# A change to a kernel

A Trainium2 kernel in raw Bass. Each change is traced through the code before it is run; then its result is given, and at the end why.

## The reference

~~~python
import numpy as np
import jax
import jax.numpy as jnp
def _softmax(x, axis=-1):
    return jax.nn.softmax(x, axis=axis)
def _gelu(x):
    return jax.nn.gelu(x, approximate=True)
def _silu(x):
    return jax.nn.silu(x)
def _sigmoid(x):
    return jax.nn.sigmoid(x)
def _layernorm(x, axis=-1, eps=1e-05):
    m = jnp.mean(x, axis=axis, keepdims=True)
    v = jnp.var(x, axis=axis, keepdims=True)
    return (x - m) / jnp.sqrt(v + eps)
def _scatter_add(tgt, idx, src, axis=0):
    return tgt.at[idx].add(src)
def _segment_sum(src, seg, n):
    return jax.ops.segment_sum(src, seg, n)
kernel_name = 'mk_adaln_d1_jaxref_r4_66eb12'
def setup_inputs(seed: int=0):
    np.random.seed(seed)
    _w = jnp.asarray
    def _L0_attn_setup():
        import jax, jax.numpy as jnp
        import numpy as np
        D_MODEL = 256
        N_HEADS = 16
        TOP_FACTOR = 5
        key = jax.random.key(seed)
        ks = jax.random.split(key, 9)
        B, L, D = (2, 1024, D_MODEL)
        s = 0.02
        return {'x': jax.random.normal(ks[0], (B, L, D), dtype=jnp.float32), 'Wq': jax.random.normal(ks[1], (D, D), dtype=jnp.float32) * s, 'bq': jnp.zeros((D,), dtype=jnp.float32), 'Wk': jax.random.normal(ks[2], (D, D), dtype=jnp.float32) * s, 'bk': jnp.zeros((D,), dtype=jnp.float32), 'Wv': jax.random.normal(ks[3], (D, D), dtype=jnp.float32) * s, 'bv': jnp.zeros((D,), dtype=jnp.float32), 'Wo': jax.random.normal(ks[4], (D, D), dtype=jnp.float32) * s, 'bo': jnp.zeros((D,), dtype=jnp.float32)}
    _L0_attn_in = _L0_attn_setup()
    def _L0_ffn_setup():
        import jax, jax.numpy as jnp
        import numpy as np
        H, F, E, TOPK = (256, 1024, 8, 2)
        B, S = (4, 256)
        key = jax.random.key(seed)
        ks = jax.random.split(key, 7)
        s_h = 1.0 / np.sqrt(H)
        s_f = 1.0 / np.sqrt(F)
        return {'x': jax.random.normal(ks[0], (B, S, H), dtype=jnp.float32), 'router_w': jax.random.uniform(ks[1], (H, E), jnp.float32, -s_h, s_h), 'router_b': jax.random.uniform(ks[2], (E,), jnp.float32, -s_h, s_h), 'w1': jax.random.uniform(ks[3], (E, H, F), jnp.float32, -s_h, s_h), 'b1': jax.random.uniform(ks[4], (E, F), jnp.float32, -s_h, s_h), 'w2': jax.random.uniform(ks[5], (E, F, H), jnp.float32, -s_f, s_f), 'b2': jax.random.uniform(ks[6], (E, H), jnp.float32, -s_f, s_f)}
    _L0_ffn_in = _L0_ffn_setup()
    _L0_c = _w((lambda *s: np.random.randn(*s).astype(np.float32) * 0.05)(2, 256))
    _L0_wmod = _w((lambda *s: np.random.randn(*s).astype(np.float32) * 0.05)(256, 6 * 256) * 256 ** (-0.5))
    _d = {'L0_attn_x': _L0_attn_in['x'], 'L0_attn_Wq': _L0_attn_in['Wq'], 'L0_attn_bq': _L0_attn_in['bq'], 'L0_attn_Wk': _L0_attn_in['Wk'], 'L0_attn_bk': _L0_attn_in['bk'], 'L0_attn_Wv': _L0_attn_in['Wv'], 'L0_attn_bv': _L0_attn_in['bv'], 'L0_attn_Wo': _L0_attn_in['Wo'], 'L0_attn_bo': _L0_attn_in['bo'], 'L0_ffn_router_w': _L0_ffn_in['router_w'], 'L0_ffn_router_b': _L0_ffn_in['router_b'], 'L0_ffn_w1': _L0_ffn_in['w1'], 'L0_ffn_b1': _L0_ffn_in['b1'], 'L0_ffn_w2': _L0_ffn_in['w2'], 'L0_ffn_b2': _L0_ffn_in['b2'], 'L0_c': _L0_c, 'L0_wmod': _L0_wmod}
    _x0 = _d['L0_attn_x']
    _d['L0_attn_x'] = jax.random.normal(jax.random.fold_in(jax.random.key(seed), 1), (2, 2048, 256), dtype=_x0.dtype)
    del _x0
    return _d
def reference(L0_attn_x, L0_attn_Wq, L0_attn_bq, L0_attn_Wk, L0_attn_bk, L0_attn_Wv, L0_attn_bv, L0_attn_Wo, L0_attn_bo, L0_ffn_router_w, L0_ffn_router_b, L0_ffn_w1, L0_ffn_b1, L0_ffn_w2, L0_ffn_b2, L0_c, L0_wmod):
    def _L0_attn_ref(x, Wq, bq, Wk, bk, Wv, bv, Wo, bo):
        import jax, jax.numpy as jnp
        import numpy as np
        D_MODEL = 256
        N_HEADS = 16
        TOP_FACTOR = 5
        B, L, D = x.shape
        H = N_HEADS
        hd = D // H
        BH = B * H
        top_u = max(1, L // TOP_FACTOR)
        def proj(W, b):
            y = x @ W.T + b
            return y.reshape(B, L, H, hd).transpose(0, 2, 1, 3).reshape(BH, L, hd)
        Q = proj(Wq, bq)
        K = proj(Wk, bk)
        V = proj(Wv, bv)
        query_norms = jnp.linalg.norm(Q, axis=2)
        _, top_idx = jax.lax.top_k(query_norms, top_u)
        Q_sel = jnp.take_along_axis(Q, top_idx[:, :, None], axis=1)
        scale = 1.0 / hd ** 0.5
        scores = jnp.einsum('bud,bld->bul', Q_sel, K) * scale
        attn = jax.nn.softmax(scores, axis=-1)
        out_sel = jnp.einsum('bul,bld->bud', attn, V)
        out_full = jnp.zeros((BH, L, hd), dtype=x.dtype)
        out_full = out_full.at[jnp.arange(BH)[:, None], top_idx].set(out_sel)
        out = out_full.reshape(B, H, L, hd).transpose(0, 2, 1, 3).reshape(B, L, D)
        return out @ Wo.T + bo
    def _L0_ffn_ref(x, router_w, router_b, w1, b1, w2, b2):
        import jax, jax.numpy as jnp
        import numpy as np
        H, F, E, TOPK = (256, 1024, 8, 2)
        B, S = (4, 256)
        bsz, seq, hid = x.shape
        xf = x.reshape(-1, hid)
        T = xf.shape[0]
        logits = xf @ router_w + router_b
        probs = jax.nn.softmax(logits, axis=-1)
        topk_w, topk_i = jax.lax.top_k(probs, TOPK)
        topk_w = topk_w / jnp.sum(topk_w, axis=-1, keepdims=True)
        gates = jnp.zeros((T, E), dtype=x.dtype)
        gates = gates.at[jnp.arange(T)[:, None], topk_i].set(topk_w)
        h = jax.nn.relu(jnp.einsum('th,ehf->tef', xf, w1) + b1)
        y = jnp.einsum('tef,efh->teh', h, w2) + b2
        out = jnp.einsum('te,teh->th', gates, y)
        return out.reshape(bsz, seq, hid)
    x = L0_attn_x
    mod = (_silu(L0_c) @ L0_wmod).reshape(L0_c.shape[0], 6, 1, -1)
    sa, ca, ga, sb, cb, gb = (mod[:, 0], mod[:, 1], mod[:, 2], mod[:, 3], mod[:, 4], mod[:, 5])
    ga = (2 * (ga >= 0) - 1) * jnp.maximum(jnp.abs(ga), 0.25)
    gb = (2 * (gb >= 0) - 1) * jnp.maximum(jnp.abs(gb), 0.25)
    h = _layernorm(x, axis=-1) * (1 + ca) + sa
    x = x + ga * _L0_attn_ref(h, L0_attn_Wq, L0_attn_bq, L0_attn_Wk, L0_attn_bk, L0_attn_Wv, L0_attn_bv, L0_attn_Wo, L0_attn_bo)
    h = _layernorm(x, axis=-1) * (1 + cb) + sb
    x = x + gb * _L0_ffn_ref(h, L0_ffn_router_w, L0_ffn_router_b, L0_ffn_w1, L0_ffn_b1, L0_ffn_w2, L0_ffn_b2)
    return x
_drawn_inputs = setup_inputs
def setup_inputs(seed=0):
    import zlib
    import numpy as np
    out = dict(_drawn_inputs(seed))
    spreads = {'L0_attn_bq': (0.0, 0.8),
     'L0_attn_bk': (0.0, 2.0),
     'L0_attn_bv': (0.0, 0.8),
     'L0_attn_bo': (0.0, 0.321)}
    factors = {'L0_attn_Wq': 8.0,
     'L0_attn_Wk': 8.0,
     'L0_attn_Wv': 8.0,
     'L0_attn_Wo': 8.0,
     'L0_ffn_router_b': 6.604,
     'L0_ffn_b1': 26.458,
     'L0_ffn_b2': 8.0}
    for name, (base, spread) in spreads.items():
        noise = np.random.default_rng([zlib.crc32(name.encode()), seed]).standard_normal(out[name].shape)
        drawn = base * np.exp(spread * noise) if base else spread * noise
        out[name] = jnp.asarray(drawn.astype(out[name].dtype))
    for name, factor in factors.items():
        out[name] = (out[name] * factor).astype(out[name].dtype)
    return out
~~~

## The kernel

This version passes the check below. Parts that the changes do not touch are left out, as marked.

~~~python
from contextlib import ExitStack
import concourse.bass as bass
from concourse import mybir
F32 = mybir.dt.float32
BF16 = mybir.dt.bfloat16
F16 = mybir.dt.float16
I32 = mybir.dt.int32
U32 = mybir.dt.uint32
ALU = mybir.AluOpType
ACT = mybir.ActivationFunctionType
AX = mybir.AxisListType.X
P = 128
B, L, D = 2, 2048, 256
# ... lines 14 to 17 left out
NT = B * TPB
KD = D // P
# ... lines 20 to 34 left out
E, F, TOPK = 8, 1024, 2
FB = F // P
MT = 256
SUB = MT // P
TILES = NT * P * TOPK // MT + E - 1
COLS = TILES * SUB
ROWS = B * L
HW = D + TOPK
WSCALE = 256.0
def wait(eng, sem, value):
    if isinstance(value, int) and value <= 0:
        return
    eng.wait_ge(sem, value)
def places(nc, own, block):
# ... lines 49 to 52 left out
    def sem(name):
        sems.append(nc.alloc_semaphore(f"{block}_{name}"))
        return sems[-1]
    own.callback(clear)
    return (lambda name, shape, dt: own.enter_context(nc.sbuf_tensor(f"{block}_{name}", shape, dt)),
            lambda name, shape, dt: own.enter_context(nc.psum_tensor(f"{block}_{name}", shape, dt)),
            sem)
def pipeline(eng, stages, trips=NT):
# ... lines 61 to 79 left out
    def __init__(self, eng, sem, base=0):
        self.eng, self.sem, self.base, self.n = eng, sem, base, 0
# ... lines 82 to 85 left out
def setup_block(nc, ctx, io, cst):
    with ExitStack() as own:
        sb, ps, sem = places(nc, own, "setup")
# ... lines 89 to 111 left out
        with nc.Block() as block:
            @block.sync
            def _(sp):
                with nc.allow_non_contiguous_dma(reason="512 elements of the conditioning vector"):
                    for k in range(KD):
                        sp.dma_start(c_in[:, k * B:(k + 1) * B], io["c"][:, k * P:(k + 1) * P].rearrange("b p -> p b")).then_inc(c_here, 16)
                sp.dma_start(wmod[:, :, 0:2 * D], wv[:, :, 0:2 * D]).then_inc(scale_here, 16)
                sp.dma_start(x[:, 0:4, :], xv[:, 0:4, :]).then_inc(cst["x_here"][0], 16)
                sp.dma_start(wmod[:, :, 2 * D:6 * D], wv[:, :, 2 * D:6 * D]).then_inc(cst["rows_here"], 16)
                for i in range(1, 8):
                    sp.dma_start(x[:, 4 * i:4 * i + 4, :], xv[:, 4 * i:4 * i + 4, :]).then_inc(cst["x_here"][i], 16)
            @block.scalar
            def _(act):
                for i, w in enumerate(("Wq", "Wv", "Wk")):
                    act.dma_start(wnat[:, i, :, :], io[w].rearrange("(m p) i -> p m i", p=P)).then_inc(w_here[i], 16)
                for i, b in enumerate(("bq", "bv")):
                    act.dma_start(bias[:, i * D:(i + 1) * D], io[b].rearrange("(a n) -> a n", a=1).broadcast_to([P, D])).then_inc(bias_here, 16)
                with nc.allow_non_contiguous_dma(reason="256 elements of the bias of K"):
                    act.dma_start(bkt[:, :], io["bk"].rearrange("(k p) -> p k", p=P)).then_inc(bias_here, 16)
                act.wait_ge(c_here, 16 * KD)
                act.activation(c_exp[:, :], c_in[:, :], ACT.Exp, scale=-1.0).then_inc(exp_done, 1)
                for i in range(3):
                    act.wait_ge(wt_ps, i + 1)
                    act.activation(wt[:, :, i * D:(i + 1) * D], p_w[i][:, :].rearrange("p (k n) -> p k n", k=KD), ACT.Copy).then_inc(wt_done, 1)
            @block.gpsimd
            def _(pool):
                pool.memset(cst["zero"][:, :], 0.0)
                step = Chain(pool, g_step)
                pool.memset(cst["eps"][:, :], EPS).then_inc(const_done, 1)
                step(pool.memset(cst["ident"][:, :], 0.0))
                pool.affine_select(out=cst["ident"][:, :], in_=cst["ident"][:, :], compare_op=ALU.not_equal, fill=1.0,
                                   base=0, pattern=[[-1, P]], channel_multiplier=1).then_inc(const_done, 1)
                step(pool.memset(cst["identb"][:, :], 0.0))
                pool.affine_select(out=cst["identb"][:, :], in_=cst["identb"][:, :], compare_op=ALU.not_equal, fill=1.0,
                                   base=0, pattern=[[-1, P]], channel_multiplier=1).then_inc(const_done, 1)
            @block.tensor
            def _(pe):
# ... lines 149 to 175 left out
            def _(dve):
# ... lines 177 to 199 left out
def project_block(nc, ctx, io, cst):
    with ExitStack() as own:
        sb, ps, sem = places(nc, own, "project")
# ... lines 203 to 225 left out
        h_done, h_ps, ht_done = sem("h_done"), sem("h_ps"), sem("ht_done")
        qv_ps, y_done, v_done, part0_done, sq_done = sem("qv_ps"), sem("y_done"), sem("v_done"), sem("part0_done"), sem("sq_done")
# ... lines 228 to 240 left out
        with nc.Block() as block:
            @block.sync
            def _(sp):
                def save_q(t):
                    sp.wait_ge(part2_done, t + 1)
                    sp.dma_start(q3v[t], q3[t % 8][:, :, :, :].rearrange("p h r d -> p (h r d)")).then_inc(q_saved[t % 8], 16)
                def save_k(j):
                    b, l0 = divmod(j * 512, L)
                    for oc in range(KD):
                        sp.wait_ge(kpart2_done, KD * j + oc + 1)
                        for r in range(PARTS):
                            n0 = b * H + oc * (P // HD)
                            sp.dma_start(io["k3_d"][n0:n0 + P // HD, r, :, l0:l0 + 512], k3[j % 2][oc][:, r, :]).then_inc(k_saved[j % 2], 16)
                unrolled([None, None, None, None, None, None, None, None, save_q, None, None, last_of_block(save_k)])
                for i in range(8):
                    sp.wait_ge(q_saved[i], 16 * NT // 8)
                for i in range(2):
                    sp.wait_ge(k_saved[i], 16 * KD * PARTS * NB // 2)
            @block.vector
            def _(dve):
                def stats(j):
                    dve.wait_ge(cst["x_here"][j], 16)
# ... lines 263 to 272 left out
                def norm(t):
                    j, i = divmod(t, BLK)
                    wait(dve, h_ps, t - R + 1)
                    dve.wait_ge(rstd_done, j + 1)
                    dve.tensor_scalar(h[t % R][:, :], x[:, t, :], mv[j % 2][:, i, 0:1], rstd[j % 2][:, i:i + 1], ALU.subtract, ALU.mult).then_inc(h_done, 1)
# ... lines 278 to 281 left out
                def evacuate(t):
# ... lines 283 to 286 left out
                    dve.tensor_tensor(y[t % R][:, :], p_qv[t % 2][:, 0:D], biasb[:, b, 0:D], ALU.add).then_inc(y_done, 1)
# ... lines 288 to 304 left out
            def _(pool):
                def heads(a):
                    return a[:, :].rearrange("p (h d) -> p h d", h=H)
                def second(t):
                    pool.wait_ge(part0_done, t + 1)
                    wait(pool, part2_done, t - R + 1)
                    pool.tensor_tensor(heads(rest[t % R]), heads(y[t % R]), q3[t % 8][:, :, 1, :], ALU.subtract).then_inc(rest_done, 1)
                def third(t):
                    pool.wait_ge(part1_done, t + 1)
                    pool.tensor_tensor(q3[t % 8][:, :, 3, :], heads(rest[t % R]), q3[t % 8][:, :, 2, :], ALU.subtract).then_inc(part2_done, 1)
                def second_k(j):
                    for oc in range(KD):
# ... lines 317 to 319 left out
                        pool.tensor_tensor(krest[oc][:, :], yk[oc][:, :], k3[j % 2][oc][:, 0, :], ALU.subtract).then_inc(krest_done, 1)
                def third_k(j):
                    for oc in range(KD):
                        pool.wait_ge(kpart1_done, KD * j + oc + 1)
                        pool.tensor_tensor(k3[j % 2][oc][:, 2, :], krest[oc][:, :], k3[j % 2][oc][:, 1, :], ALU.subtract).then_inc(kpart2_done, 1)
                unrolled([None, None, None, None, None, second, third, last_of_block(second_k), None, last_of_block(third_k)])
            @block.scalar
            def _(act):
# ... lines 328 to 331 left out
                def copy_ht(t):
                    act.wait_ge(h_ps, t + 1)
                    wait(act, qv_ps, t - 2 * BLK + 1)
                    wait(act, k_ps, KD * (t // BLK - 1))
                    act.activation(ht[t // BLK % 2][:, :, t % BLK, :], p_h[t % 2][:, 0:D].rearrange("p (k n) -> p k n", k=KD), ACT.Copy).then_inc(ht_done, 1)
                    if t % BLK == 0 and t // BLK + 1 < NB:
                        deviation(t // BLK + 1)
                def first(t):
                    act.wait_ge(y_done, t + 1)
                    wait(act, q_saved[t % 8], 16 * (t // 8))
                    act.activation(q3[t % 8][:, :, 0:2, :], y[t % R][:, :].rearrange("p (h d) -> p h d", h=H).unsqueeze(2).broadcast_to([P, H, 2, HD]), ACT.Copy).then_inc(part0_done, 1)
# ... lines 343 to 365 left out
            def _(pe):
# ... lines 367 to 396 left out
def select_block(nc, ctx, io, cst):
    with ExitStack() as own:
        sb, ps, sem = places(nc, own, "select")
# ... lines 400 to 418 left out
        before = sb("before", [P, P], F16)
# ... lines 420 to 445 left out
        with nc.Block() as block:
            @block.sync
            def _(sp):
                for c in range(CLEARS):
                    sp.dma_start(attn[c], cst["zero"][:, 0:W].unsqueeze(1).broadcast_to([P, NT // CLEARS, W])).then_inc(cleared, 16)
                sp.dma_start(io["mod_d"], cst["mod"][:, :, :]).then_inc(mod_saved, 16)
                sp.dma_start(io["q3_d"][B * L * H:, :], cst["zero"][:, 0:HELD * HD // 2].bitcast(BF16)).then_inc(mod_saved, 16)
                sp.wait_ge(mod_saved, 32)
                sp.wait_ge(cleared, 16 * CLEARS)
            @block.gpsimd
            def _(pool):
# ... lines 457 to 484 left out
            def _(pe):
# ... lines 486 to 488 left out
                                     cst["ident"][:, :], start=True, stop=True, tile_position=(0, N * s))
# ... lines 490 to 513 left out
            def _(dve):
# ... lines 515 to 593 left out
def attend_block(nc, ctx, io, cst):
    with ExitStack() as own:
        sb, ps, sem = places(nc, own, "attend")
# ... lines 597 to 637 left out
        def steps(eng, run):
            for c in range(U):
                run(c, c)
            with eng.Fori(1, N // U - 1) as i:
                for c in range(U):
                    run(U * i + c, c)
            for c in range(U):
                run(N - U + c, c)
        def has(n):
            return not isinstance(n, int) or 0 <= n < N
        with nc.Block() as block:
            @block.sync
            def _(sp):
                def load_k(n, u):
                    wait(sp, b_ps, TPB * (n - U + 1))
                    rows = io["k3_d"][bass.ds(n, 1)].rearrange("a r d l -> (a r d) l")
                    for at, count in STACK_K:
                        sp.dma_start(kt[u][at * HD:(at + count) * HD, :], rows[0:count * HD, :]).then_inc(k_here[u], 16)
                steps(sp, load_k)
            @block.gpsimd
            def _(pool):
                def gather(n):
                    wait(pool, q_ps, n - U + 1)
                    for c in range(FULL):
                        pool.indirect_dma_start(out=qsel[n % U][:, c, :], out_offset=None, in_=io["q3_d"],
                                                in_offset=bass.IndirectOffsetOnAxis(ap=cst["idx"][:, n, c:c + 1], axis=0)).then_inc(q_here[n % U], 16)
                def gather_tails(g):
                    wait(pool, q_ps, GH * g)
                    pool.indirect_dma_start(out=qtail[:, :], out_offset=None, in_=io["q3_d"],
                                            in_offset=bass.IndirectOffsetOnAxis(ap=cst["tidx"][:, g:g + 1], axis=0)).then_inc(tail_here, 16)
# ... lines 668 to 710 left out
            def _(dve):
# ... lines 712 to 765 left out
            def _(act):
                def queries(n, u):
                    act.wait_ge(q_ps, n + 1)
                    wait(act, b_ps, TPB * (n - U + 1))
                    act.activation(qt[u][0:KR, 0:TOP], q_bank[0:KR, 0:TOP], ACT.Copy).then_inc(q_done, 1)
                def max_rows(n, u):
                    act.wait_ge(mrow_ps, n + 1)
                    act.activation(qt[u][KR:KR + 3, 0:TOP], p_mb[KR:KR + 3, 0:TOP], ACT.Copy).then_inc(mrow_done, 1)
# ... lines 774 to 777 left out
                def products(n):
                    act.wait_ge(pv_ps, GRP * (n + 1))
                    wait(act, out_ps, n)
                    act.activation(pvs[:, :], p_o[:, 0:TOP], ACT.Copy).then_inc(pvs_done, 1)
# ... lines 782 to 796 left out
            def _(pe):
# ... lines 798 to 882 left out
                def run(n, u):
                    pe.wait_ge(mrow_done, n + 1)
                    for j in range(TPB):
# ... lines 886 to 903 left out
                        if has(n + 1) and j == 13:
# ... lines 905 to 907 left out
                steps(pe, run)
                values(N - 1, U - 1, GRP - 1)
                results(N - 1, U - 1)
def route_block(nc, ctx, io, cst):
    with ExitStack() as own:
        logit = own.enter_context(nc.sbuf_tensor("logit", [P, NT, E], F32))
        tiles = ExitStack()
# ... lines 915 to 920 stand in the diff
        rw = sb("rw", [P, KD, E], F32)
        rb = sb("rb", [P, E], F32)
# ... lines 923 to 940 left out
        row = lambda b, j: mod[:, bass.ds(b, 1), j * D:(j + 1) * D].rearrange("p a d -> p (a d)")
# ... lines 942 to 945 left out
        at_ps, at_done, y_ps, xb_done, x2_done, x2_saved = sem("at_ps"), sem("at_done"), sem("y_ps"), sem("xb_done"), sem("x2_done"), [sem(f"x2_saved{i}") for i in range(4)]
        mv_done, sd_done, xn_done, h2_done, h2_ps, h2t_done = sem("mv_done"), sem("sd_done"), sem("xn_done"), sem("h2_done"), sem("h2_ps"), sem("h2t_done")
        stats_turn = sem("stats_turn")
        l_ps, l_done, g_step, whi_done, wlo_done = sem("l_ps"), sem("l_done"), sem("g_step"), sem("whi_done"), sem("wlo_done")
        wt_ps, wt_done, res_step, norm_step = sem("wt_ps"), sem("wt_done"), sem("res_step"), sem("norm_step")
        attn = io["attn_d"][0:B * L * H, :].rearrange("(t p h) d -> t p (h d)", p=P, h=H)
        xv = io["x"].rearrange("b (t p) d -> (b t) p d", p=P)
        x2v = io["acc_d"][0:ROWS, :].rearrange("(t p) d -> t p d", p=P)
        h2v = io["h2_d"].rearrange("(t p) w -> t p w", p=P)[:, :, 0:D]
        h2_saved, spare_saved = [sem(f"h2_saved{i}") for i in range(4)], sem("spare_saved")
        w1v = io["w1"].rearrange("e (k p) f -> p e k f", p=P)
        w2v = io["w2"].rearrange("e (s b p) n -> p e s b n", p=P, s=2)
        def piece(c):
            return wraw[c][:, :] if c < 2 else wraw[c][:, :].rearrange("p (b n) -> p b n", n=D)
        def wpart(e, c, part):
            if c < 2:
                return cst["w1"][:, bass.ds(e, 1), c, part, :].rearrange("p a f -> p (a f)")
            return cst["w2"][:, bass.ds(e, 1), (c - 2) * FB // 2:(c - 1) * FB // 2, part, :].rearrange("p a b n -> p (a b) n")
        with nc.Block() as block:
            @block.sync
            def _(sp):
# ... lines 967 to 974 left out
                def load(t, c):
                    wait(sp, at_ps, t - 3)
                    sp.dma_start(ain[c][:, :], attn[bass.ds(t, 1)].rearrange("a p d -> (a p) d")).then_inc(ain_here[c], 16)
                    wait(sp, x2_done, t - 3)
                    sp.dma_start(xin[c][:, :], xv[bass.ds(t, 1)].rearrange("a p d -> (a p) d")).then_inc(xin_here[c], 16)
                    e = t // 4
                    wait(sp, wlo_done, t - 3)
                    if c < 2:
                        src = w1v[:, bass.ds(e, 1), c, :]
                        dst = wraw[c][:, :].rearrange("p (a f) -> p a f", a=1)
                    else:
                        src = w2v[:, bass.ds(e, 1), c - 2, :, :].rearrange("p a b n -> p (a b) n")
                        dst = wraw[c][:, :].rearrange("p (b n) -> p b n", n=D)
                    sp.dma_start(dst, src).then_inc(w_here[c], 16)
                def save(t, c):
# ... lines 990 to 997 stand in the diff
                sp.wait_ge(spare_saved, 16 * SUB)
                for c in range(4):
                    sp.wait_ge(h2_saved[c], 16 * NT // 4)
                    sp.wait_ge(x2_saved[c], 16 * NT // 4)
            @block.tensor
            def _(pe):
                pe.wait_ge(const_here, 16 * (6 + E))
                for k in range(KD):
                    for m in range(KD):
                        pe.transpose(p_t[0][:, k * D + m * P:k * D + (m + 1) * P], wo[:, m, k * P:(k + 1) * P], cst["ident"][:, :])
                pe.transpose(p_t[1][:, 0:E * FB], b1n[:, :], cst["ident"][0:E * FB, 0:E * FB]).then_inc(wt_ps, 1)
                pe.wait_ge(wt_done, 1 + B)
                def turn(t, c):
                    pe.wait_ge(ain_here[c], 16 * (t // 4 + 1))
                    wait(pe, at_done, t - 1)
                    for k in range(KD):
                        last = pe.transpose(p_t[c % 2][:, k * P:(k + 1) * P], ain[c][:, k * P:(k + 1) * P], cst["ident"][:, :])
                    last.then_inc(at_ps, 1)
                def project(t, c):
# ... lines 1017 to 1020 left out
                    last.then_inc(y_ps, 1)
                def turn_h(t, c):
                    pe.wait_ge(h2_done, t + 1)
# ... lines 1024 to 1035 left out
            def _(act):
                act.wait_ge(wt_ps, 1)
                act.activation(cst["b1t"][:, :], p_t[1][:, 0:E * FB], ACT.Copy).then_inc(wt_done, 1)
                def copy_at(t, c):
                    act.wait_ge(at_ps, t + 1)
                    wait(act, y_ps, t - 1)
                    act.activation(at[c % 2][:, :], p_t[c % 2][:, 0:D], ACT.Copy).then_inc(at_done, 1)
                    act.wait_ge(w_here[c], 16 * (t // 4 + 1))
                    e = t // 4
                    act.activation(wpart(e, c, 0), piece(c), ACT.Copy, scale=WSCALE).then_inc(whi_done, 1)
                def deviation(t, c):
# ... lines 1047 to 1053 stand in the diff
                pipeline(act, [copy_at, None, deviation, None, None, copy_h])
            @block.gpsimd
            def _(pool):
# ... lines 1057 to 1060 left out
                def bias(t, c):
                    pool.wait_ge(xin_here[c], 16 * (t // 4 + 1))
                    pool.tensor_tensor(xin[c][:, :], xin[c][:, :], boga[:, bass.ds(t // TPB, 1), :].rearrange("p a d -> p (a d)"), ALU.add).then_inc(xb_done, 1)
# ... lines 1064 to 1070 stand in the diff
                pipeline(pool, [bias, None, None, None, modulate])
            @block.vector
            def _(dve):
# ... lines 1074 to 1078 left out
                def residual(t, c):
                    one = Chain(dve, res_step, t)
                    dve.wait_ge(y_ps, t + 1)
# ... lines 1082 to 1087 left out
                    dve.sem_inc(stats_turn, 1)
                    dve.bn_aggr(mv[c][:, :], st[:, :]).then_inc(mv_done, 1)
                def cut(t, c):
                    dve.wait_ge(whi_done, t + 1)
                    dve.scalar_tensor_tensor(out=wpart(t // 4, c, 1), in0=piece(c), scalar=WSCALE, in1=wpart(t // 4, c, 0),
                                             op0=ALU.mult, op1=ALU.subtract).then_inc(wlo_done, 1)
                def normal(t, c):
                    one = Chain(dve, norm_step, t)
                    dve.wait_ge(sd_done, t + 1)
# ... lines 1097 to 1106 stand in the diff
            SH = [P, NT, E]
            rev, w, l2, posn = sb("rev", SH, F32), sb("w", SH, F32), sb("l2", SH, F32), sb("posn", SH, F32)
            oh = [sb(f"oh{i}", SH, F32) for i in range(2)]
            m = [sb(f"m{i}", [P, NT], F32) for i in range(2)]
            wm = sb("wm", [P, NT], F32)
            both = sb("both", SH, BF16)
            upper, full = sb("upper", [P, P], BF16), sb("full", [P, P], BF16)
            keep, te, incl, excl = (sb(x_, [P, E, NT], F32) for x_ in ("keepf", "te", "incl", "excl"))
            ci = sb("ci", [P, E], I32)
# ... lines 1116 to 1131 left out
            hot_done, id_ps, gate_done, gate_saved = sem("hot_done"), sem("id_ps"), sem("gate_done"), sem("gate_saved")
            gate = sb("gate", [P, NT, TOPK], F32)
            pm = ps("p_rank", [P, 512], F32)
            const_done, g_step, v_step, both_done = sem("const_done"), sem("g_step"), sem("v_step"), sem("both_done")
# ... lines 1136 to 1145 left out
            with nc.Block() as block:
                @block.gpsimd
                def _(pool):
                    step = Chain(pool, g_step)
                    pool.iota(rev[:, :, :], [[0, NT], [-1, E]], base=E, channel_multiplier=0, allow_small_or_imprecise_dtypes=True)
                    pool.iota(jt[:, :, :], [[1, TILES], [0, E]], base=0, channel_multiplier=0, allow_small_or_imprecise_dtypes=True)
                    pool.iota(ramp[:, :], [[1, P]], base=0, channel_multiplier=0, allow_small_or_imprecise_dtypes=True)
                    pool.iota(idle[:, :].rearrange("p (t s) -> p t s", s=SUB), [[0, TILES], [P, SUB]], base=ROWS, channel_multiplier=1, allow_small_or_imprecise_dtypes=True)
                    pool.iota(code[:, :, :, 0], [[0, NT], [0, TOPK]], base=0, channel_multiplier=1, allow_small_or_imprecise_dtypes=True)
                    pool.iota(code[:, :, :, 1], [[1, NT], [NT, TOPK]], base=1, channel_multiplier=0, allow_small_or_imprecise_dtypes=True)
                    pool.memset(full[:, :], 1.0)
                    pool.memset(onesE[:, :], 1.0)
                    step(pool.memset(keep[:, :, :], 1.0))
                    step(pool.memset(keep[:, :, 0], 0.0))
                    step(pool.memset(upper[:, :], 0.0))
                    pool.affine_select(out=upper[:, :], in_=upper[:, :], compare_op=ALU.is_ge, fill=1.0, base=0,
                                       pattern=[[-1, P]], channel_multiplier=1).then_inc(const_done, 1)
                @block.sync
# ... lines 1164 to 1170 stand in the diff
                    act.wait_ge(dl_done, 1)
                    act.activation(ex[:, :], dl[:, :], ACT.Exp).then_inc(ex_done, 1)
                @block.tensor
                def _(pe):
                    pe.wait_ge(const_done, 1)
                    pe.wait_ge(both_done, 1)
                    flat = both[:, :, :].rearrange("p t e -> p (t e)")
                    pe.matmul(pm[:, 0:NT * E], upper[:, :], flat, start=True, stop=True)
                    pe.matmul(pm[:, NT * E:2 * NT * E], full[:, :], flat, start=True, stop=True).then_inc(rank_ps, 1)
                    def place(t, c):
                        pe.wait_ge(hot_done, t + 1)
                        first, final = isinstance(t, int) and t == 0, isinstance(t, int) and t == NT - 1
                        for k in range(TOPK):
                            last = pe.matmul(p_id[:, 0:2 * COLS], lane1[c][:, k, :], col1[c][:, k, :],
                                             start=(first and k == 0), stop=(final and k == TOPK - 1))
                        last.then_inc(id_ps, 1)
                    quads(pe, place)
                @block.vector
                def _(dve):
# ... lines 1190 to 1202 left out
                    dve.tensor_tensor(both[:, :, :], oh[0][:, :, :], oh[1][:, :, :], ALU.add).then_inc(both_done, 1)
                    dve.tensor_tensor(dl[:, :], m[1][:, :], m[0][:, :], ALU.subtract).then_inc(dl_done, 1)
# ... lines 1205 to 1228 left out
                    dve.reciprocal(gate[:, :, 0], slot[:, :]).then_inc(gate_done, 1)
                    dve.wait_ge(gate_done, 1)
                    dve.tensor_tensor(gate[:, :, 1], ex[:, :], gate[:, :, 0], ALU.mult).then_inc(gate_done, 1)
# ... lines 1232 to 1245 left out
                    pick = cst["pick"]
# ... lines 1247 to 1251 left out
                    step(dve.tensor_scalar(cst["batch"][:, 1, :], gef[:, :], float(L), None, ALU.is_ge))
                    step(dve.tensor_scalar(cst["batch"][:, 0, :], gef[:, :], float(L), None, ALU.is_lt))
# ... lines 1254 to 1259 left out
                    step(dve.tensor_scalar(cst["expert"][:, :], et[:, :], float(E - 1), None, ALU.min))
def expert_block(nc, ctx, io, cst):
# ... lines 1262 to 1270 stand in the diff
        ys = [sb(f"ys{i}", [P, SUB, D], F32) for i in range(2)]
        both = [sb(f"both{i}", [P, SUB, TOPK], F32) for i in range(2)]
# ... lines 1273 to 1284 stand in the diff
        take_done, turn = sem("take_done"), sem("turn")
        both_done, gate_done, gbp_done, gbr_done, sum_done = sem("both_done"), sem("gate_done"), sem("gbp_done"), sem("gbr_done"), sem("sum_done")
        gb = lambda b: cst["mod2"][:, b, 3 * D:4 * D]
        def expert_of(eng, j):
            return eng.value_load(cst["expert"][0:1, bass.ds(j, 1)], min_val=0, max_val=E - 1)
        def steps(eng, body):
            for j in range(3):
                body(j, j % 2)
            with eng.Fori(1, TILES // 2 - 1) as i:
                body(2 * i + 1, 1)
                body(2 * i + 2, 0)
            for j in (TILES - 2, TILES - 1):
                body(j, j % 2)
        def has(j):
# ... lines 1299 to 1309 stand in the diff
                        pool.indirect_dma_start(out=xs[u][:, s, :], out_offset=None, in_=io["h2_d"],
                                                in_offset=bass.IndirectOffsetOnAxis(ap=take[u][:, s:s + 1], axis=0)).then_inc(x_here[u], 16)
                def scatter(j, u):
                    pool.wait_ge(y_done, SUB * (j + 1))
                    wait(pool, y_saved[1 - u], 16 * SUB * ((j + u) // 2))
                    pool.sem_inc(turn, 1)
                    for s in range(SUB):
                        pool.indirect_dma_start(out=io["acc_d"], out_offset=bass.IndirectOffsetOnAxis(ap=drop[u][:, s:s + 1], axis=0),
# ... lines 1318 to 1320 left out
                def body(j, u):
                    if has(j + 2):
                        gather(j + 2, u)
                    if has(j - 1):
                        scatter(j - 1, 1 - u)
                steps(pool, body)
                scatter(TILES - 1, 0)
                pool.wait_ge(y_saved[0], 16 * SUB * ((TILES + 1) // 2))
# ... lines 1329 to 1353 stand in the diff
                    s, half = divmod(g, 2)
                    if half == 0:
                        wait(pe, y_done, SUB * j + s - SUB + 1)
                        if s == 0:
                            pe.wait_ge(hlo_done, G * (j + 1))
                    for f in range(half * FB // 2, (half + 1) * FB // 2):
                        for n, (hp, part) in enumerate(((hhi, 0), (hhi, 1), (hlo, 0))):
                            w = cst["w2"][:, bass.ds(e, 1), f, part, :].rearrange("p a n -> p (a n)")
# ... lines 1362 to 1368 stand in the diff
                    for g in range(G):
# ... lines 1370 to 1387 stand in the diff
                        act.wait_ge(h_ps, G * j + g + 1)
                        wait(act, hlo_done, G * j + g - 1)
# ... lines 1390 to 1403 stand in the diff
            @block.vector
            def _(dve):
                def finish(j, u, s):
                    e = expert_of(dve, j)
                    dve.wait_ge(y_ps, SUB * j + s + 1)
                    if s == 0:
                        wait(dve, y_saved[u], 16 * SUB * ((j - u) // 2))
                        dve.tensor_copy(drop[u][:, :], cst["drop"][:, bass.ds(SUB * j, SUB)])
                    b2 = row_of(cst["b2"][:, bass.ds(e, 1), :], D)
                    dve.scalar_tensor_tensor(out=ys[u][:, s, :], in0=p_2[s][:, 0:D], scalar=1.0 / WSCALE, in1=b2, op0=ALU.mult, op1=ALU.add).then_inc(sum_done, 1)
                    dve.wait_ge(gbp_done, SUB * j + s + 1)
                    wait(dve, y_done, SUB * (j - 1) + s + 1)
                    dve.scalar_tensor_tensor(out=gbr[s][:, :], in0=gb(0), scalar=cst["batch"][:, 0, bass.ds(SUB * j + s, 1)], in1=gbp[s][:, :], op0=ALU.mult, op1=ALU.add).then_inc(gbr_done, 1)
                    dve.wait_ge(sum_done, SUB * j + s + 1)
                    dve.wait_ge(gbr_done, SUB * j + s + 1)
                    dve.scalar_tensor_tensor(out=ys[u][:, s, :], in0=ys[u][:, s, :], scalar=gate[u][:, s:s + 1], in1=gbr[s][:, :], op0=ALU.mult, op1=ALU.mult).then_inc(y_done, 1)
# ... lines 1420 to 1431 stand in the diff
                def body(j, u):
                    if has(j + 2):
                        rows_of(j + 2, u)
                    for g in range(G):
                        dve.wait_ge(relu_done, FB * j + 2 * g + 2)
                        wait(dve, y_ps, SUB * (j - 1))
# ... lines 1438 to 1452 stand in the diff
                finish(TILES - 1, 0, 1)
def copy_block(nc, ctx, io, cst):
    with ExitStack() as own:
        sb, ps, sem = places(nc, own, "copy")
# ... lines 1457 to 1460 left out
        with nc.Block() as block:
            @block.sync
            def _(sp):
                for c in range(0, PIECES, 2):
                    sp.dma_start(out[c], acc[c]).then_inc(copied[0], 16)
                sp.wait_ge(copied[0], 16 * PIECES // 2)
            @block.scalar
            def _(act):
                for c in range(1, PIECES, 2):
                    act.dma_start(out[c], acc[c]).then_inc(copied[1], 16)
                act.wait_ge(copied[1], 16 * PIECES // 2)
def build_program(nc, io):
    with ExitStack() as ctx:
# ... lines 1474 to 1480 stand in the diff
        cst = dict(ident=sb("ident", [P, P], F32), identb=sb("identb", [P, P], BF16), eps=sb("eps", [P, 1], F32))
        with ExitStack() as att:
            sb = lambda name, shape, dt: att.enter_context(nc.sbuf_tensor(name, shape, dt))[:]
            cst.update(idx=sb("idx", [P, N, QT - 1], U32), tidx=sb("tidx", [P, N // 4], U32), zero=sb("zero", [P, B * L * D // (P * NT)], F32))
            with ExitStack() as pre:
                sb = lambda name, shape, dt: pre.enter_context(nc.sbuf_tensor(name, shape, dt))[:]
                _, _, sem = places(nc, pre, "load")
                cst.update(x_here=[sem(f"x_here{i}") for i in range(NT // 4)], rows_here=sem("rows_here"))
# ... lines 1489 to 1496 left out
        sb = lambda name, shape, dt: ctx.enter_context(nc.sbuf_tensor(name, shape, dt))[:]
        cst.update(mod2=sb("mod2", [P, B, 4 * D], F32), b1t=sb("b1t", [P, E * FB], F32), b2=sb("b2", [P, E, D], F32),
                   take=sb("take", [P, COLS], U32), drop=sb("drop", [P, COLS], U32), pick=sb("pick", [P, COLS, TOPK], F32), batch=sb("batch", [P, B, COLS], F32), expert=sb("expert", [P, TILES], I32),
                   w1=sb("w1", [P, E, KD, 2, F], F16), w2=sb("w2", [P, E, FB, 2, D], F16))
# ... lines 1501 to 1512 left out
    arrays, io = {}, {}
# ... lines 1514 to 1516 left out
        io[short] = nc.dram_tensor(f"in_{name}", a.shape, mybir.dt.from_np(a.dtype), kind="ExternalInput").ap()
# ... lines 1518 to 1521 left out
~~~

## The check

Each version is built for the chip and then run in the instruction-level simulator with its race detector on. The run must end, and the outputs must be finite and agree with the reference within bounds. A version can fail by a data race, a semaphore race, a deadlock, NaN or inf, wrong values, a read of memory that it has not written, or a refusal by the build. The simulator fills memory that was never written with NaN and refuses most reads of bytes that still belong to an earlier tile. The race detector takes semaphore waits and drains, with what follows from them, as order. Queue order serves between TensorE's matmuls and transposes, except in the row-tile case below; on another engine it does not order a compute instruction's write after an earlier compute instruction's read, whatever the distance. It also counts as data races, when nothing orders them, two engines on one PSUM bank and 32-partition quadrant, reads included; two matmuls from different row tiles of one tiling mode into one bank and quadrant; and two Pool instructions in which different Q7 cores both read or both write the same 16 partitions, the cores being counted from each operand's start partition. A wait on an engine's compute instruction covers its earlier compute instructions. Most reads of SBUF or PSUM bytes last written under another tensor's name are refused, padding included.

## Change 1, to the kernel above

~~~diff
--- before.py
+++ after.py
@@ -915,6 +915,8 @@
         sb, ps, sem = places(nc, tiles, "route")
         WCH = 1024
         h2 = [sb(f"h2{i}", [P, D], F32) for i in range(4)]
+        h16 = [sb(f"h16{i}", [P, 2, D], F16) for i in range(4)]
+        hi_done, lo_done = sem("hi_done"), sem("lo_done")
         wraw = [sb(f"wraw{i}", [P, WCH], F32) for i in range(4)]
         wo = sb("wo", [P, KD, D], F32)
         wot = sb("wot", [P, B, KD, D], F32)
@@ -990,8 +992,8 @@
                     sp.wait_ge(x2_done, t + 1)
                     sp.dma_start(x2v[bass.ds(t, 1)].rearrange("a p d -> (a p) d"), x2[c][:, :]).then_inc(x2_saved[c], 16)
                 def save_h(t, c):
-                    sp.wait_ge(h2_done, t + 1)
-                    sp.dma_start(h2v[bass.ds(t, 1)].rearrange("a p d -> (a p) d"), h2[c][:, :]).then_inc(h2_saved[c], 16)
+                    sp.wait_ge(lo_done, t + 1)
+                    sp.dma_start(h2v[bass.ds(t, 1)].rearrange("a p d -> (a p) d"), h16[c][:, :, :].rearrange("p a d -> p (a d)").bitcast(I32)).then_inc(h2_saved[c], 16)
                 pipeline(sp, [load, None, None, None, save, None, None, save_h])
                 for s in range(SUB):
                     sp.dma_start(io["acc_d"][ROWS + s * P:ROWS + (s + 1) * P, :], bo[:, :]).then_inc(spare_saved, 16)
@@ -1047,7 +1049,12 @@
                     act.wait_ge(mv_done, t + 1)
                     wait(act, xn_done, t - 1)
                     act.activation(sd[c % 2][:, :], mv[c][:, 1:2], ACT.Sqrt, bias=cst["eps"][:, 0:1]).then_inc(sd_done, 1)
+                def high_part(t, c):
+                    act.wait_ge(h2_done, t + 1)
+                    wait(act, h2_saved[c], 16 * (t // 4))
+                    act.activation(h16[c][:, 0, :], h2[c][:, :], ACT.Copy).then_inc(hi_done, 1)
                 def copy_h(t, c):
+                    high_part(t, c)
                     act.wait_ge(h2_ps, t + 1)
                     wait(act, l_ps, t - 1)
                     act.activation(h2t[c % 2][:, :], p_h[c % 2][:, 0:D], ACT.Copy).then_inc(h2t_done, 1)
@@ -1064,7 +1071,7 @@
                 def modulate(t, c):
                     pool.wait_ge(xn_done, t + 1)
                     one = Chain(pool, g_step, 2 + t)
-                    wait(pool, h2_saved[c], 16 * (t // 4))
+                    wait(pool, lo_done, t - 3)
                     wait(pool, h2_ps, t - 3)
                     one(pool.tensor_tensor(xn[c % 2][:, :], xn[c % 2][:, :], row(t // TPB, 2), ALU.mult))
                     pool.tensor_tensor(h2[c][:, :], xn[c % 2][:, :], row(t // TPB, 1), ALU.add).then_inc(h2_done, 1)
@@ -1097,10 +1104,13 @@
                     wait(dve, h2_done, t - 1)
                     one(dve.reciprocal(rstd[c % 2][:, :], sd[c % 2][:, :]))
                     dve.tensor_scalar(xn[c % 2][:, :], x2[c][:, :], mv[c][:, 0:1], rstd[c % 2][:, 0:1], ALU.subtract, ALU.mult).then_inc(xn_done, 1)
+                def rest_part(t, c):
+                    dve.wait_ge(hi_done, t + 1)
+                    dve.tensor_tensor(h16[c][:, 1, :], h2[c][:, :], h16[c][:, 0, :], ALU.subtract).then_inc(lo_done, 1)
                 def add_rb(t, c):
                     dve.wait_ge(l_ps, t + 1)
                     dve.tensor_tensor(logit[:, bass.ds(t, 1), :].rearrange("p a e -> p (a e)"), p_l[c % 2][:, 0:E], rb[:, :], ALU.add).then_inc(l_done, 1)
-                pipeline(dve, [None, cut, residual, normal, None, None, None, add_rb])
+                pipeline(dve, [None, cut, residual, normal, None, None, rest_part, add_rb])
         tiles.close()
         with ExitStack() as mine:
             sb, ps, sem = places(nc, mine, "slots")
@@ -1164,7 +1174,7 @@
                 def _(sp):
                     sp.wait_ge(gate_done, 2)
                     with nc.allow_non_contiguous_dma(reason="two gates for each row"):
-                        sp.dma_start(io["h2_d"].rearrange("(t p) w -> p t w", p=P)[:, :, D:HW], gate[:, :, :]).then_inc(gate_saved, 16)
+                        sp.dma_start(io["h2_d"].rearrange("(t p) w -> p t w", p=P)[:, :, D:HW], gate[:, :, :].bitcast(I32)).then_inc(gate_saved, 16)
                     sp.wait_ge(gate_saved, 16)
                 @block.scalar
                 def _(act):
@@ -1262,9 +1272,8 @@
     with ExitStack() as own:
         sb, ps, sem = places(nc, own, "expert")
         XB = 2
-        xs = [sb(f"xs{i}", [P, SUB, HW], F32) for i in range(XB)]
-        xhi = [sb(f"xhi{i}", [P, KD, MT], F16) for i in range(2)]
-        xlo = [sb(f"xlo{i}", [P, KD, MT], F16) for i in range(2)]
+        xs = [sb(f"xs{i}", [P, SUB, HW], I32) for i in range(XB)]
+        xt = [sb(f"xt{i}", [P, 2, KD, MT], F16) for i in range(2)]
         hr = [sb(f"hr{i}", [P, 2, MT], F32) for i in range(2)]
         hhi = [sb(f"hhi{i}", [P, FB, MT], F16) for i in range(2)]
         hlo = [sb(f"hlo{i}", [P, FB, MT], F16) for i in range(2)]
@@ -1273,12 +1282,12 @@
         gate = [sb(f"gate{i}", [P, SUB], F32) for i in range(2)]
         gbp = [sb(f"gbp{i}", [P, D], F32) for i in range(SUB)]
         gbr = [sb(f"gbr{i}", [P, D], F32) for i in range(SUB)]
-        p_x = ps("p_x", [P, KD, MT], F32)
         p_1 = [ps(f"p_1{i}", [P, 2, MT], F32) for i in range(4)]
         p_2 = [ps(f"p_2{i}", [P, 512], F32) for i in range(2)]
         x_here, y_saved = [sem(f"x_here{i}") for i in range(XB)], [sem(f"y_saved{i}") for i in range(2)]
-        x_ps, xhi_done, xlo_done, h_ps, relu_done, hhi_done, hlo_done, y_ps, y_done = (
-            sem("x_ps"), sem("xhi_done"), sem("xlo_done"), sem("h_ps"), sem("relu_done"), sem("hhi_done"), sem("hlo_done"), sem("y_ps"), sem("y_done"))
+        xt_here, x_turn = [sem(f"xt_here{i}") for i in range(2)], sem("x_turn")
+        h_ps, relu_done, hhi_done, hlo_done, y_ps, y_done = (
+            sem("h_ps"), sem("relu_done"), sem("hhi_done"), sem("hlo_done"), sem("y_ps"), sem("y_done"))
         G = FB // 2
         take = [sb(f"take{i}", [P, SUB], U32) for i in range(2)]
         drop = [sb(f"drop{i}", [P, SUB], U32) for i in range(2)]
@@ -1299,11 +1308,21 @@
             return not isinstance(j, int) or 0 <= j < TILES
         assert TILES % 2 == 1
         with nc.Block() as block:
+            @block.sync
+            def _(sp):
+                def turn(j, u):
+                    sp.wait_ge(x_here[u], 16 * SUB * ((j - u) // 2 + 1))
+                    sp.sem_inc(x_turn, 1)
+                    wait(sp, h_ps, G * (j - 1))
+                    sp.sem_inc(x_turn, 1)
+                    for s in range(SUB):
+                        sp.dma_start_transpose(xt[u][:, :, :, s * P:(s + 1) * P].rearrange("p a k n -> p (a k) n"), xs[u][:, s, 0:D].bitcast(F16)).then_inc(xt_here[u], 16)
+                steps(sp, turn)
             @block.gpsimd
             def _(pool):
                 def gather(j, u):
                     pool.wait_ge(take_done, j + 1)
-                    wait(pool, x_ps, j - 1)
+                    wait(pool, xt_here[u], 16 * SUB * ((j - u) // 2))
                     wait(pool, both_done, j - 1)
                     pool.sem_inc(turn, 1)
                     for s in range(SUB):
@@ -1329,25 +1348,17 @@
                 pool.wait_ge(y_saved[1], 16 * SUB * (TILES // 2))
             @block.tensor
             def _(pe):
-                def turn(j, u):
-                    pe.wait_ge(x_here[u], 16 * SUB * ((j - u) // 2 + 1))
-                    wait(pe, xhi_done, j)
-                    wait(pe, xlo_done, j)
-                    for s in range(SUB):
-                        for k in range(KD):
-                            last = pe.transpose(p_x[:, k, s * P:(s + 1) * P], xs[u][:, s, k * P:(k + 1) * P], cst["ident"][:, :])
-                    last.then_inc(x_ps, 1)
                 def hidden(j, u, g, e):
                     if g == 0:
-                        pe.wait_ge(xlo_done, j + 1)
+                        pe.wait_ge(xt_here[u], 16 * SUB * ((j - u) // 2 + 1))
                     wait(pe, relu_done, FB * (j - 1) + 2 * (g + 1))
                     for f in range(2):
                         c0 = (2 * g + f) * P
                         n = 0
-                        for part, xp in ((0, xhi), (0, xlo), (1, xhi)):
+                        for part, xpart in ((0, 0), (0, 1), (1, 0)):
                             for k in range(KD):
                                 w = cst["w1"][:, bass.ds(e, 1), k, part, c0:c0 + P].rearrange("p a f -> p (a f)")
-                                last = pe.matmul(p_1[g][:, f, :], w, xp[u][:, k, :], start=(n == 0), stop=(n == 3 * KD - 1))
+                                last = pe.matmul(p_1[g][:, f, :], w, xt[u][:, xpart, k, :], start=(n == 0), stop=(n == 3 * KD - 1))
                                 n += 1
                     last.then_inc(h_ps, 1)
                 def output(j, u, g, e):
@@ -1362,7 +1373,6 @@
                             last = pe.matmul(p_2[s][:, 0:D], hp[u][:, f, s * P:(s + 1) * P], w, start=(f == 0 and n == 0), stop=(f == FB - 1 and n == 2))
                     if half == 1:
                         last.then_inc(y_ps, 1)
-                turn(0, 0)
                 def body(j, u):
                     e = expert_of(pe, j)
                     before = expert_of(pe, j - 1) if has(j - 1) else None
@@ -1370,18 +1380,12 @@
                         hidden(j, u, g, e)
                         if has(j - 1):
                             output(j - 1, 1 - u, g, before)
-                        if g == 1 and has(j + 1):
-                            turn(j + 1, 1 - u)
                 steps(pe, body)
                 last_e = expert_of(pe, TILES - 1)
                 for g in range(G):
                     output(TILES - 1, 0, g, last_e)
             @block.scalar
             def _(act):
-                def high(j, u):
-                    act.wait_ge(x_ps, j + 1)
-                    wait(act, h_ps, G * (j - 1))
-                    act.activation(xhi[u][:, :, :], p_x[:, :, :], ACT.Copy).then_inc(xhi_done, 1)
                 def body(j, u):
                     e = expert_of(act, j)
                     for g in range(G):
@@ -1390,14 +1394,11 @@
                         for f in range(2):
                             act.activation(hr[g % 2][:, f, :], p_1[g][:, f, :], ACT.Relu, bias=cst["b1t"][:, bass.ds(e * FB + 2 * g + f, 1)],
                                            scale=1.0 / WSCALE).then_inc(relu_done, 1)
-                        if g == 1 and has(j + 1):
-                            high(j + 1, 1 - u)
                         if has(j - 1) and g < SUB:
                             late(j - 1, g)
                 def late(j, s):
                     wait(act, gbr_done, SUB * (j - 1) + s + 1)
                     act.activation(gbp[s][:, :], gb(1), ACT.Copy, scale=cst["batch"][:, 1, bass.ds(SUB * j + s, 1)]).then_inc(gbp_done, 1)
-                high(0, 0)
                 steps(act, body)
                 for s in range(SUB):
                     late(TILES - 1, s)
@@ -1420,12 +1421,9 @@
                 def rows_of(j, u):
                     wait(dve, x_here[u], 16 * SUB * ((j - u) // 2))
                     dve.tensor_copy(take[u][:, :], cst["take"][:, bass.ds(SUB * j, SUB)]).then_inc(take_done, 1)
-                def low(j, u):
-                    dve.wait_ge(xhi_done, j + 1)
-                    dve.tensor_tensor(xlo[u][:, :, :], p_x[:, :, :], xhi[u][:, :, :], ALU.subtract).then_inc(xlo_done, 1)
                 def gates(j, u):
-                    dve.wait_ge(xlo_done, j + 1)
-                    dve.tensor_tensor(both[u][:, :, :], xs[u][:, :, D:HW], cst["pick"][:, bass.ds(SUB * j, SUB), :], ALU.mult).then_inc(both_done, 1)
+                    dve.wait_ge(x_here[u], 16 * SUB * ((j - u) // 2 + 1))
+                    dve.tensor_tensor(both[u][:, :, :], xs[u][:, :, D:HW].bitcast(F32), cst["pick"][:, bass.ds(SUB * j, SUB), :], ALU.mult).then_inc(both_done, 1)
                     dve.wait_ge(both_done, j + 1)
                     wait(dve, y_done, SUB * (j - 1))
                     dve.tensor_reduce(gate[u][:, :], both[u][:, :, :], AX, ALU.add).then_inc(gate_done, 1)
@@ -1438,15 +1436,12 @@
                         dve.tensor_copy(hhi[u][:, 2 * g:2 * g + 2, :], hr[g % 2][:, :, :]).then_inc(hhi_done, 1)
                         dve.wait_ge(hhi_done, G * j + g + 1)
                         dve.tensor_tensor(hlo[u][:, 2 * g:2 * g + 2, :], hr[g % 2][:, :, :], hhi[u][:, 2 * g:2 * g + 2, :], ALU.subtract).then_inc(hlo_done, 1)
-                        if g == 1 and has(j + 1):
-                            low(j + 1, 1 - u)
                         if has(j - 1) and g >= 2:
                             finish(j - 1, 1 - u, g - 2)
                     if has(j + 1):
                         gates(j + 1, 1 - u)
                 rows_of(0, 0)
                 rows_of(1, 1)
-                low(0, 0)
                 gates(0, 0)
                 steps(dve, body)
                 finish(TILES - 1, 0, 0)
@@ -1474,7 +1469,7 @@
         sb = lambda name, shape, dt: ctx.enter_context(nc.sbuf_tensor(name, shape, dt))[:]
         io["attn_d"] = nc.dram_tensor("attn_d", (B * L * H + P, HD), F32).ap()
         io["acc_d"] = nc.dram_tensor("acc_d", (ROWS + SUB * P, D), F32).ap()
-        io["h2_d"] = nc.dram_tensor("h2_d", (B * L, HW), F32).ap()
+        io["h2_d"] = nc.dram_tensor("h2_d", (B * L, HW), I32).ap()
         io["mod_d"] = nc.dram_tensor("mod_d", (P, B, 6 * D), F32).ap()
         io["q3_d"] = nc.dram_tensor("q3_d", (B * L * H + P, HELD * HD), BF16).ap()
         io["k3_d"] = nc.dram_tensor("k3_d", (N, PARTS, HD, L), BF16).ap()
~~~

### Trace

1. The hunks, in order.
 - Route allocations: `h16[0..3]` [P,2,D] F16 are added, with `hi_done` and `lo_done`.
 - Route `save_h`: it waits on `lo_done` and stores `h16` as I32.
 - Route ACT: `high_part` is called at the head of `copy_h`.
 - Route Pool: `modulate` swaps its wait on `h2_saved[c]` for `lo_done, t - 3`.
 - Route DVE: `rest_part` enters at pipeline stage 6.
 - Slots: the gate store is bitcast to I32.
 - Expert allocations: `xs` becomes I32, `xt` replaces `xhi`/`xlo`, `p_x` goes, `xt_here[2]` and `x_turn` arrive, and three semaphores go.
 - Expert SP: `turn` issues two DMA transposes per tile. `gather` waits on `xt_here`.
 - Expert PE: `turn` is removed and `hidden` reads `xt`. ACT `high` and DVE `low` are removed.
 - Expert DVE: `gates` waits on `x_here` and bitcasts `xs`.
 - `h2_d` becomes I32.

2. Space. Route grows by 4·2·256·2 = 4096 bytes per partition. The persistent part includes `w1` 65536, `w2` 65536, `mod2` 8192, `b2` 8192, `pick`/`batch` 624 each, `take`/`drop` 312 each, and 156, 256 and about 772 more: about 150.5 KB. Printed route names give `wraw` 16384, `h2` 4096, `h16` 4096, `wo` 2048, `wot` 4096, `logit` 1024. The ring buffers `ain`, `xin`, `x2`, `at`, `xn`, `h2t` would be about 18 KB if one row wide. That is near 200 KB of about 212,800 bytes, but the declarations are left out, so the total cannot be formed exactly. In expert, `xt` is 2·2·2·256·2 = 4096 bytes, the same as the four removed tensors, and `xs` keeps its size. PSUM shrinks by one bank.

3. Route data. Does the row hold what the reader expects? `h16[c][:, 0, :]` holds 256 halves of the high part and `[:, 1, :]` 256 of the rest, so the flattened row is 512 halves = 256 words, which fills columns 0:256 of `h2_d`. Source and destination are both I32, so no cast is asked of the SP queue, where the Trainium skill (DMA page) allows none. The gate store covers [P,32,2] words in columns 256:258, again I32 to I32.

4. Route hazards on `h2[c]`. At t=4, c=0, `modulate` waits `lo_done` >= 1, which is `rest_part(0)`. That instruction waited `hi_done` >= 1, so ACT's read of tile 0 is covered too; PE's read is covered by `wait(pool, h2_ps, t - 3)`. At t=31 the value is 28, tile 27, same slot 3. SP no longer reads `h2`. Closed.

5. Route hazards on `h16[c]`. ACT writes half 0 at t=4 after `h2_saved[0]` >= 16, the full count of the store of tile 0. DVE writes half 1 after `hi_done` >= 5, and so after the same store. DVE's earlier read of half 0 preceded `lo_done`, hence the store. The next increment of `h2_saved[0]` comes from `save_h(4)`, which needs `lo_done` >= 5, after ACT's wait: one set of increments can meet it. At the end SP waits 16·8 on each. Closed.

6. Can the pipeline lock? Stage k of tile t runs in trip t+k. `modulate(t)` in Pool trip t+4 needs `rest_part(t-4)` in DVE trip t+2. That trip also holds `residual(t)`, `cut(t+1)` and `normal(t-1)`; `normal(t-1)` needs `h2_done` >= t-2, that is `modulate(t-3)`. None needs `modulate(t)`. `rest_part(t-4)` needs `high_part(t-4)`, in ACT trip t+1, which needs the store of t-8, in SP trip t-1. SP trip t-1 starts with `load(t-1)`, which waits `wlo_done` >= t-4, from `cut(t-5)` in DVE trip t-4. All dependencies go to earlier trips, whichever order the stages take inside a trip. `high_part` before `h2_ps` is safe: `turn_h` itself waits only on `h2_done` and earlier matters as printed. Closed, with the rest of `turn_h` unseen.

7. Expert: shapes of the transpose. The source `xs[u][:, s, 0:D].bitcast(F16)` is [128, 512]. The destination slice has step 512 for `a` and 256 for `k`, so `(a k)` merges to 4 blocks with step 256, each 128 halves long. Block 2a+k of the source holds part a, columns 128k to 128k+127, which lands in `xt[u][:, a, k, s*128:...]`. The matmul reads `xt[u][:, xpart, k, :]` [128,256] with parts (0,0),(0,1),(1,0): the same three products as before. The split's arithmetic is also the same, F32 minus F16 into F16, so values do not move.

8. Is the transpose legal? It is issued from SP (HWDGE), 2-byte dtype, 128 partitions, destination in SBUF, as the Trainium skill's DMA page asks. The page also lists "SBUF alignment: 32-byte aligned". The destination offset is s·256 bytes, fine given an aligned base. The source offset inside `xs[u]` is s·258·4 = 1032 bytes for s=1, and 1032 = 32·32 + 8. So the second source starts 8 bytes past a 32-byte line. The row does not say whether it binds the source side as well; the crossbar works "on the S2M write side", which points at the destination. This does not close fully and stays as a risk of refusal.

9. Do two transposing streams meet? All transposes come from SP; the Pool gathers have no transpose. One stream, so the corruption warning does not apply. Successive transposes write disjoint columns and read disjoint rows.

10. Order on `xs[u]`. `turn(0)`: `x_here[0]` >= 32, both gathers landed. `gather(2)`, u=0: `xt_here[0]` >= 32·1, both transposes of tile 0 done, and `both_done` >= 1 covers DVE's gate read. At j=38, u=0: `xt_here[0]` >= 32·19, tile 36. Good. The next increments of `x_here[0]` come after this and after `take_done`, which follows DVE's `rows_of` wait at the same value. No wait can be met by a mix.

11. Order on `xt[u]`. `turn(2)` waits `h_ps` >= 4·1, all of `hidden(0)`. PE waits `xt_here[0]` >= 32 at j=0, 64 at j=2. Increments for tile 2 come only after `h_ps` >= 4, behind PE's first wait. The last transposes (tiles 37 and 38) are waited for by PE at 32·19 and 32·20, so nothing is in flight at the clear. `x_turn` is never waited on and only separates the waits.

12. Waits that went with `low`. `gates(j)` formerly waited on DVE's own `xlo_done`, which also covered earlier DVE instructions. Is `both[u]` now rewritten after an uncovered read? `gates(2)` writes `both[0]`, read by `tensor_reduce` of tile 0. Between them `gates(1)` executes `dve.wait_ge(both_done, 2)` on an instruction later than that reduce, so it is covered. `gate[u]` keeps its wait on `y_done`. The `hhi` and `hlo` waits stand unchanged, and so do ACT's on `hlo_done`.

13. Deadlock in expert. Pool trip j: `gather(j+2)` needs `take_done` from `rows_of(j+2)` at the head of DVE body j, `both_done` >= j+1 from the tail of DVE body j-1, and `turn(j)`. `turn(j)` needs `gather(j)`, in Pool trip j-2, and `hidden(j-2)`. `gates(j+1)` in DVE body j needs `gather(j+1)`, in Pool trip j-1, before `scatter(j-2)`. `scatter(j-1)` needs `finish(j-1)` in DVE body j, which needs `hidden(j)` and so `gather(j)`. No cycle. The first two gathers stand in left-out lines.

14. Weighing. No race, wrong index or cycle was found. The riskiest new access is the crossbar read and write of `xs` and `xt`, ordered by `wait(pool, xt_here[u], 16 * SUB * ((j - u) // 2))` and `wait(sp, h_ps, G * (j - 1))`. What remains is the 1032-byte source offset, then route space. The forecast is a pass, with a build refusal as the main alternative.

Verdict before the run: it passes the check (chance of passing: 75 in 100).

### Result

The version passed the check. It also gave the right result on a Trainium2 chip.

## Why change 1 passed

A near version produced NaN or inf:

~~~text
NonfiniteError: slots_gate has 256 nan elements, 1.5625%
~~~

From that version to this one (the hunks that bear on the fault; 3 others are left out):

~~~diff
--- before.py
+++ after.py
@@ -40,6 +40,5 @@
 COLS = TILES * SUB
 ROWS = B * L
-HX = 2 * D
-HW = HX + 2 * TOPK
+HW = D + TOPK
 WSCALE = 256.0
 def wait(eng, sem, value):
@@ -1176,5 +1175,5 @@
                     sp.wait_ge(gate_done, 2)
                     with nc.allow_non_contiguous_dma(reason="two gates for each row"):
-                        sp.dma_start(io["h2_d"].rearrange("(t p) w -> p t w", p=P)[:, :, HX:HW], gate[:, :, :].bitcast(F16)).then_inc(gate_saved, 16)
+                        sp.dma_start(io["h2_d"].rearrange("(t p) w -> p t w", p=P)[:, :, D:HW], gate[:, :, :].bitcast(I32)).then_inc(gate_saved, 16)
                     sp.wait_ge(gate_saved, 16)
                 @block.scalar
@@ -1274,5 +1273,5 @@
         sb, ps, sem = places(nc, own, "expert")
         XB = 2
-        xs = [sb(f"xs{i}", [P, SUB, HW], F16) for i in range(XB)]
+        xs = [sb(f"xs{i}", [P, SUB, HW], I32) for i in range(XB)]
         xt = [sb(f"xt{i}", [P, 2, KD, MT], F16) for i in range(2)]
         hr = [sb(f"hr{i}", [P, 2, MT], F32) for i in range(2)]
@@ -1314,8 +1313,9 @@
                 def turn(j, u):
                     sp.wait_ge(x_here[u], 16 * SUB * ((j - u) // 2 + 1))
+                    sp.sem_inc(x_turn, 1)
                     wait(sp, h_ps, G * (j - 1))
                     sp.sem_inc(x_turn, 1)
                     for s in range(SUB):
-                        sp.dma_start_transpose(xt[u][:, :, :, s * P:(s + 1) * P].rearrange("p a k n -> p (a k) n"), xs[u][:, s, 0:HX]).then_inc(xt_here[u], 16)
+                        sp.dma_start_transpose(xt[u][:, :, :, s * P:(s + 1) * P].rearrange("p a k n -> p (a k) n"), xs[u][:, s, 0:D].bitcast(F16)).then_inc(xt_here[u], 16)
                 steps(sp, turn)
             @block.gpsimd
@@ -1470,5 +1470,5 @@
         io["attn_d"] = nc.dram_tensor("attn_d", (B * L * H + P, HD), F32).ap()
         io["acc_d"] = nc.dram_tensor("acc_d", (ROWS + SUB * P, D), F32).ap()
-        io["h2_d"] = nc.dram_tensor("h2_d", (B * L, HW), F16).ap()
+        io["h2_d"] = nc.dram_tensor("h2_d", (B * L, HW), I32).ap()
         io["mod_d"] = nc.dram_tensor("mod_d", (P, B, 6 * D), F32).ap()
         io["q3_d"] = nc.dram_tensor("q3_d", (B * L * H + P, HELD * HD), BF16).ap()
~~~

The easiest place to break was the dtype under which mixed rows cross DRAM. A row of `h2_d` holds two kinds of data: 512 fp16 values and two fp32 gates. The near version declared the row F16 and stored `gate[:, :, :].bitcast(F16)`, so each gate became two fp16 numbers. The lower one is only mantissa bits, and where its five exponent bits are all ones with a nonzero rest it reads as NaN.

The message names `slots_gate`, and the count fits. [128, 32, 2] gates viewed as F16 are 16384 elements, and 256 of them are 1.5625%. That is also 1 in 32 of the 8192 lower halves, the expected share for a five-bit pattern.

The fp32 gates themselves were not shown to be wrong. The message does not state the rule, but its tensor name and its count imply it: the checker tests a DMA's source for finiteness in the operand's dtype. `gate[:, :, :].bitcast(I32)` with `h2_d` and `xs` as I32 prevents it, because an integer word cannot be NaN. The F16 view returns only in `xs[u][:, s, 0:D].bitcast(F16)`, over the 256 words that hold true fp16 values. With equal dtypes on both sides the DMA page gives no cast, so the near version's bytes would likely arrive intact on a chip (not run).

The trace in hindsight. The forecast was right. Steps 4, 5, 10 and 11 decided it by closing the buffer reuse and the semaphore counts, and these hold on recount. Step 3 met the deciding line but asked only about a cast; that a float view of gate bits can be NaN was never tested. Step 6 is false in "All dependencies go to earlier trips": `bias(t)` waits on `xin_here[c]` from `load(t)`, and both are stage 0 of trip t. The chain it lists does go back. The pass settles step 8's source offset of 1032 bytes, on the chip too, and step 2's route space. Steps 2, 6 and 13 leaned partly on left-out lines.

To carry over. When a change packs values of several dtypes into one DRAM row, check under which dtype each DMA reads them: in this checker, fp32 bits viewed as F16 can count as NaN, while an integer view cannot.
